# A change to a kernel

A Trainium2 kernel in raw Bass. Each change is traced through the code before it is run; then its result is given, and at the end why.

## The inputs

From the reference program:

~~~python
kernel_name = 'mk_rec_standalone_d1_rec_r8_d56f49'
~~~

The reference program's inputs, by name, type and shape:

~~~text
r_feature_vals: float32 [1024, 39]
r_feature_ids: int32 [1024, 39]
L0_rec_emb: float32 [125000, 16]
L0_rec_bias_emb: float32 [125000, 1]
L0_rec_cin_W0: float32 [200, 1521]
L0_rec_cin_b0: float32 [200]
L0_rec_cin_W1: float32 [200, 3900]
L0_rec_cin_b1: float32 [200]
L0_rec_cin_W2: float32 [200, 3900]
L0_rec_cin_b2: float32 [200]
L0_rec_dnn_W0: float32 [400, 624]
L0_rec_dnn_b0: float32 [400]
L0_rec_dnn_W1: float32 [400, 400]
L0_rec_dnn_b1: float32 [400]
L0_rec_fc_W: float32 [1, 800]
L0_rec_fc_b: float32 [1]
~~~

## The kernel

This version passes the check below.

~~~python
from contextlib import ExitStack
import concourse.bass as bass
from concourse import mybir
P = 128
BATCH = 1024
FIELDS = 39
DIM = 16
VOCAB = 125000
EMB_COLS = DIM + 1
OUTS = 200
HID = 100
DNN = 400
TILES = BATCH // P
CHUNKS = TILES * DIM
SHIFTS = FIELDS // 2 + 1
PAIRS = SHIFTS * FIELDS
X_ROW = FIELDS + SHIFTS - 1
K_LAYER = [PAIRS, HID * FIELDS, HID * FIELDS]
KT = [-(-(k + 1) // P) for k in K_LAYER]
KT_ALL = sum(KT)
COL0 = [P * sum(KT[:n]) for n in range(3)]
QUARTER = 32
H_QUARTER = HID // 4
Q_COLS = QUARTER * KT[1]
GROUP = 4
GROUPS = [-(-k // GROUP) for k in KT]
RING = 4
PIECES = [1, 4, 4]
HSPLIT = [-(-(2 * GROUP * QUARTER * j) // FIELDS) for j in range(4)] + [H_QUARTER]
WHOLE = [None, 6, 3]
assert 4 * Q_COLS == P * KT[1] == P * KT[2] and H_QUARTER * FIELDS < Q_COLS
DENSE_K = [FIELDS * DIM, DNN]
ROWS = [[P] * k for k in KT] + [[min(P, k - t) for t in range(0, k, P)] for k in DENSE_K]
SIZE = [GROUP, GROUP, GROUP, 2, GROUP]
GROUPS += [-(-len(ROWS[job]) // SIZE[job]) for job in (3, 4)]
FIRST, SECOND = 3, 4
DKT = len(ROWS[FIRST]) + len(ROWS[SECOND])
STAGE = 1000
STAGES = 8
F32 = mybir.dt.float32
F32R = mybir.dt.float32r
I32 = mybir.dt.int32
ALU = mybir.AluOpType
ACT = mybir.ActivationFunctionType
AX_X = mybir.AxisListType.X
SPLIT_GROUPS = [GROUPS[0], GROUPS[1] - 1, GROUPS[2] - 1]
STEP = sum(SPLIT_GROUPS)
LAST = CHUNKS - 1
DENSE_STEP = GROUPS[FIRST] + GROUPS[SECOND]
CIN_GROUPS = STEP * CHUNKS
assert STEP % RING == 0 and DENSE_STEP % RING == 0
def first_group(i):
    return 2 * SPLIT_GROUPS[0] + SPLIT_GROUPS[1] + STEP * (i - 1)
def dense_group(i):
    return CIN_GROUPS + GROUPS[FIRST] + DENSE_STEP * (i - 1)
SLOT = first_group(1) % RING
DENSE_SLOT = dense_group(1) % RING
def groups_of(job, c):
    return [(job, c, q) for q in range(GROUPS[job])]
def whole(job, q):
    return job in (1, 2) and q == WHOLE[job]
def splits_in(groups):
    return sum(1 for job, c, q in groups if not whole(job, q))
def step_groups(i):
    l0, l1 = groups_of(0, i + 1), groups_of(1, i)
    return l0[:1] + l1[:3] + l0[1:] + l1[3:] + groups_of(2, i - 1)
L0_DONE = 4
L1_DONE = 9
def dense_groups(i):
    return groups_of(FIRST, i) + groups_of(SECOND, i - 1)
def group_tiles(job, q):
    return range(SIZE[job] * q, min(SIZE[job] * (q + 1), len(ROWS[job])))
def group_parts(job, q):
    parts = []
    for t in group_tiles(job, q):
        at = (t % SIZE[job]) * P
        if parts and parts[-1][0] == ROWS[job][t]:
            parts[-1] = (parts[-1][0], slice(parts[-1][1].start, at + P))
        else:
            parts.append((ROWS[job][t], slice(at, at + P)))
    return parts
def weights_at(layer, t):
    before = sum(KT[n] - (GROUP if WHOLE[n] is not None else 0) for n in range(layer))
    skipped = WHOLE[layer] is not None and t >= GROUP * (WHOLE[layer] + 1)
    return (before + t - (GROUP if skipped else 0)) * 2 * OUTS
def start_groups():
    return groups_of(0, 0) + groups_of(0, 1) + groups_of(1, 0)
def is_first(c):
    return isinstance(c, int) and c == 0
def tail_groups():
    return groups_of(1, LAST) + groups_of(2, LAST - 1) + groups_of(2, LAST) + groups_of(FIRST, 0) + dense_groups(1)
def rec_kernel(nc, x_store, vals, ids, table, w0_ab, w0_ba, w1, w2, d0, d0_b, d1, d1_b, fc_w, fc_b, out):
    with ExitStack() as ctx:
        def sb(name, shape, dt):
            return ctx.enter_context(nc.sbuf_tensor(name, shape, dt))
        def sem(name):
            return ctx.enter_context(nc.semaphore(name))
        W = sb("W", [P, weights_at(2, KT[2])], F32R)
        w_whole = sb("w_whole", [P, 2, GROUP, OUTS], F32)
        x_whole = sb("x_whole", [P, 2, GROUP * P], F32)
        prods = sb("prods", [P, KT_ALL * P], F32)
        xhi = sb("xhi", [P, RING, GROUP * P], F32R)
        xlo = sb("xlo", [P, RING, GROUP * P], F32R)
        xin = sb("xin", [P, 2 * DIM * X_ROW], F32)
        xq = sb("xq", [P, 2, 4, DIM * FIELDS], F32)
        raw = sb("raw", [P, FIELDS * EMB_COLS], F32)
        val = sb("val", [P, TILES * FIELDS], F32)
        idi = sb("idi", [P, TILES * FIELDS], I32)
        idf = sb("idf", [P, TILES * FIELDS], F32)
        neg = sb("neg", [P, TILES * FIELDS], F32)
        idx = sb("idx", [P, FIELDS], I32)
        fbias = sb("fbias", [P, TILES * FIELDS], F32)
        ident = sb("ident", [P, P], F32)
        fcw = sb("fcw", [P, 2 * OUTS + DNN], F32)
        fcb = sb("fcb", [P, 1], F32)
        acc_lo = sb("acc_lo", [P, 3, OUTS], F32)
        acc_sum = sb("acc_sum", [P, 3, OUTS], F32)
        hq = [sb("h1q", [P, 4, H_QUARTER], F32), sb("h2q", [P, 4, H_QUARTER], F32)]
        spent = sb("spent", [P, 3, OUTS], F32)
        part = sb("part", [P, 3 * CHUNKS], F32)
        dense_part = sb("dense_part", [P, TILES], F32)
        sums = sb("sums", [P, 4 * TILES], F32)
        total = sb("total", [P, 3 * TILES], F32)
        score = sb("score", [P, TILES], F32)
        n0, n1 = len(ROWS[FIRST]) * DNN, len(ROWS[SECOND]) * DNN
        raw_d0 = prods[:, 0:n0].rearrange("p (k o) -> p k o", o=DNN)
        raw_d1 = prods[:, n0:n0 + n1].rearrange("p (k o) -> p k o", o=DNN)
        dense_bias = prods[:, n0 + n1:n0 + n1 + 2 * DNN]
        dense_w = W[:, 0:DKT * 2 * DNN].rearrange("p (k two o) -> p k two o", two=2, o=DNN)
        assert n0 + n1 + 2 * DNN <= COL0[2] and DKT * 2 * DNN <= weights_at(2, 0)
        dense_x = raw[:, 0:DENSE_K[0]]
        at = COL0[2]
        dense_sum = [prods[:, at:at + DNN], prods[:, at + DNN:at + 2 * DNN]]
        dense_h = prods[:, at + 2 * DNN:at + 3 * DNN]
        dense_spent = prods[:, at + 3 * DNN:at + 4 * DNN]
        def quartered_products(layer):
            return prods[:, COL0[layer]:COL0[layer] + 4 * Q_COLS].rearrange("p (q c) -> p q c", q=4)
        turn = [ctx.enter_context(nc.psum_tensor(f"turn{r}", [P, GROUP * P], F32)) for r in range(RING)]
        acc = [ctx.enter_context(nc.psum_tensor(f"acc{n}", [P, 512], F32)) for n in range(3)]
        s_small = sem("small_loaded")
        s_wwhole = sem("whole_weights_loaded")
        s_fc = sem("fc_loaded")
        s_stage = [sem(f"staged{n}") for n in range(STAGES)]
        s_wsum = sem("w0_summed")
        s_whi = sem("weights_high")
        s_wlo = sem("weights_low")
        s_pad = sem("pads_set")
        s_ident = sem("ident_set")
        s_ids = sem("ids_step")
        s_mark = sem("pool_waited")
        s_idx = sem("idx_copied")
        s_gather = sem("rows_gathered")
        s_xin = sem("inputs_scaled")
        s_xstore = sem("inputs_stored")
        s_xq = sem("inputs_quartered")
        s_prod = [sem(f"products{n}") for n in range(3)]
        s_turn = [sem(f"turned{n}") for n in range(5)]
        s_xhi = sem("x_high")
        s_xlo = sem("x_low")
        s_mm = sem("split_group_multiplied")
        s_mmw = [None, sem("whole_group1_multiplied"), sem("whole_group2_multiplied")]
        s_acclo = [sem(f"acc_low_copied{n}") for n in range(3)]
        s_acc = [sem(f"acc_summed{n}") for n in range(5)]
        s_hq = [sem("h1_quartered"), sem("h2_quartered")]
        s_dot = [sem(f"fc_dotted{n}") for n in range(3)]
        s_draw = sem("dense_raw_loaded")
        s_dwhi = sem("dense_weights_high")
        s_dwlo = sem("dense_weights_low")
        s_dx = sem("dense_x_copied")
        s_dh = sem("dense_hidden")
        s_ddot = sem("dense_dotted")
        s_fin = sem("final_step")
        s_out = sem("output_stored")
        block = ctx.enter_context(nc.Block())
        per = STAGE // OUTS
        pieces = []
        for layer, src in ((0, w0_ab), (1, w1), (2, w2)):
            for t0, t1 in ([(0, KT[0])] if layer == 0 else
                           [(0, GROUP * WHOLE[layer]), (GROUP * (WHOLE[layer] + 1), KT[layer])]):
                for t in range(t0, t1, per):
                    n = min(per, t1 - t)
                    pieces.append((src, t, weights_at(layer, t), n, "first" if layer == 0 else "whole"))
                    if layer == 0:
                        pieces.append((w0_ba, t, weights_at(layer, t), n, "second"))
        splits = [i for i, p in enumerate(pieces) if p[4] != "first"]
        def staged(i):
            return prods[:, STAGE * (i % STAGES):STAGE * (i % STAGES) + pieces[i][3] * OUTS]
        def splits_before_reuse(i):
            old = i - STAGES + (pieces[i - STAGES][4] == "first")
            return sum(1 for k in splits if k <= old)
        def split_source(i):
            return staged(i - 1 if pieces[i][4] == "second" else i).rearrange("p (k o) -> p k o", o=OUTS)
        def weight_half(i, half):
            _, _, at, n, _ = pieces[i]
            return W[:, at:at + n * 2 * OUTS].rearrange("p (k two o) -> p k two o", two=2, o=OUTS)[:, :, half, :]
        @block.sync
        def _(sp):
            sp.dma_start(idi[:], ids.rearrange("(p t) m -> p (t m)", p=P)).then_inc(s_small, 16)
            sp.dma_start(val[:], vals.rearrange("(p t) m -> p (t m)", p=P)).then_inc(s_small, 16)
            for i, (src, t, at, n, kind) in enumerate(pieces):
                if i >= STAGES:
                    sp.wait_ge(s_wlo, splits_before_reuse(i))
                sp.dma_start(staged(i).rearrange("p (k o) -> p k o", k=n),
                             src[:, t:t + n, :]).then_inc(s_stage[i % STAGES], 16)
            for n, src in ((1, w1), (2, w2)):
                sp.dma_start(w_whole[:, n - 1, :, :],
                             src[:, GROUP * WHOLE[n]:GROUP * (WHOLE[n] + 1), :]).then_inc(s_wwhole, 16)
            sp.dma_start(fcw[:], fc_w.partition_broadcast(P)).then_inc(s_fc, 16)
            sp.dma_start(fcb[:], fc_b.partition_broadcast(P)).then_inc(s_fc, 16)
            def quarter_inputs(tile, reuse):
                sp.wait_ge(s_xin, 3 * tile + 3)
                if reuse:
                    sp.wait_ge(s_prod[2], (tile - 1) * (PIECES[2] * DIM))
                sp.dma_start(x_store[bass.ds(tile * P, P), :].rearrange("p (d m) -> p d m", m=FIELDS),
                             xin[:, bass.ds((tile % 2) * (DIM * X_ROW), DIM * X_ROW)].rearrange(
                                 "p (d x) -> p d x", x=X_ROW)[:, :, 0:FIELDS]).then_inc(s_xstore, 16)
                sp.wait_ge(s_xstore, 16 * tile + 16)
                for i in range(4):
                    sp.dma_start(xq[QUARTER * i:QUARTER * (i + 1), bass.ds(tile % 2, 1), :, :].squeeze(1),
                                 x_store[bass.ds(tile * P, P), :].rearrange(
                                     "(q s) x -> s q x", q=4)).then_inc(s_xq, 16)
            quarter_inputs(0, False)
            quarter_inputs(1, False)
            with sp.Fori(2, TILES) as tile:
                quarter_inputs(tile, True)
            sp.wait_ge(s_turn[0], GROUPS[0] * CHUNKS)
            sp.wait_ge(s_turn[1], GROUPS[1] * CHUNKS)
            sp.dma_start(raw_d0, d0).then_inc(s_draw, 16)
            sp.dma_start(raw_d1, d1).then_inc(s_draw, 16)
            sp.dma_start(dense_bias[:, 0:DNN], d0_b.partition_broadcast(P)).then_inc(s_draw, 16)
            sp.dma_start(dense_bias[:, DNN:2 * DNN], d1_b.partition_broadcast(P)).then_inc(s_draw, 16)
            def load_dense(tile):
                sp.dma_start(dense_x, x_store[bass.ds(tile * P, P), :]).then_inc(s_dx, 16)
            load_dense(0)
            with sp.Fori(1, TILES) as tile:
                sp.wait_ge(s_turn[FIRST], GROUPS[FIRST] * tile)
                load_dense(tile)
            sp.wait_ge(s_fin, 6)
            sp.dma_start(out.rearrange("(p t) -> p t", p=P), score[:]).then_inc(s_out, 16)
            sp.wait_ge(s_out, 16)
        @block.gpsimd
        def _(pool):
            def waited():
                pool.sem_inc(s_mark, 1)
            def copy_idx(tile):
                nc.gpsimd.tensor_copy(idx[:], idi[:, bass.ds(tile * FIELDS, FIELDS)]).then_inc(s_idx, 1)
                pool.wait_ge(s_idx, tile + 1)
                waited()
            def gather(m):
                nc.gpsimd.indirect_dma_start(
                    out=raw[:, m * EMB_COLS:(m + 1) * EMB_COLS], out_offset=None, in_=table,
                    in_offset=bass.IndirectOffsetOnAxis(ap=idx[:, m:m + 1], axis=0)).then_inc(s_gather, 16)
            def scale(tile):
                pool.wait_ge(s_gather, tile * (16 * FIELDS) + 16 * FIELDS)
                waited()
                rows = raw[:].rearrange("p (m d) -> p d m", d=EMB_COLS)
                v = val[:, bass.ds(tile * FIELDS, FIELDS)]
                x = xin[:, bass.ds((tile % 2) * (DIM * X_ROW), DIM * X_ROW)].rearrange("p (d x) -> p d x", x=X_ROW)
                more = X_ROW - FIELDS
                nc.gpsimd.tensor_tensor(x[:, :, 0:FIELDS], rows[:, 0:DIM, :],
                                        v.unsqueeze(1).broadcast_to([P, DIM, FIELDS]), ALU.mult).then_inc(s_xin, 1)
                nc.gpsimd.tensor_tensor(x[:, :, FIELDS:X_ROW], rows[:, 0:DIM, 0:more],
                                        v[:, 0:more].unsqueeze(1).broadcast_to([P, DIM, more]),
                                        ALU.mult).then_inc(s_xin, 1)
                nc.gpsimd.tensor_tensor(fbias[:, bass.ds(tile * FIELDS, FIELDS)], rows[:, DIM, :], v,
                                        ALU.mult).then_inc(s_xin, 1)
                pool.wait_ge(s_xin, 3 * tile + 3)
                waited()
            def product0(c, tile, d, reuse):
                if reuse:
                    pool.wait_ge(s_turn[0], GROUPS[0] * c)
                    waited()
                x = xin[:, bass.ds((tile % 2) * (DIM * X_ROW) + d * X_ROW, X_ROW)]
                wrapped = bass.AP(tensor=x.tensor, offset=x.offset, ap=[list(x.ap[0]), [1, SHIFTS], [1, FIELDS]])
                nc.gpsimd.tensor_tensor(
                    prods[:, 0:PAIRS].rearrange("p (s a) -> p s a", a=FIELDS),
                    x[:, 0:FIELDS].unsqueeze(1).broadcast_to([P, SHIFTS, FIELDS]), wrapped,
                    ALU.mult).then_inc(s_prod[0], 1)
            def product(layer, c, tile, d, reuse):
                pool.wait_ge(s_hq[layer - 1], 4 * c + 4)
                waited()
                out = quartered_products(layer)
                x = xq[:].rearrange("p t q x -> p (t q) x")
                x = x[:, bass.ds((tile % 2) * 4, 4), bass.ds(d * FIELDS, FIELDS)]
                for j in range(PIECES[layer]):
                    a, b = HSPLIT[j], HSPLIT[j + 1]
                    if reuse:
                        last = min(2 * j + 3, GROUPS[layer])
                        pool.wait_ge(s_turn[layer], GROUPS[layer] * (c - 1) + last)
                        waited()
                    nc.gpsimd.tensor_tensor(
                        out[:, :, a * FIELDS:b * FIELDS].rearrange("p q (h m) -> p q h m", m=FIELDS),
                        hq[layer - 1][:, :, a:b].unsqueeze(3).broadcast_to([P, 4, b - a, FIELDS]),
                        x.unsqueeze(2).broadcast_to([P, 4, b - a, FIELDS]), ALU.mult).then_inc(s_prod[layer], 1)
            def step(k, m):
                def chunk(m):
                    return k * DIM + m, k + m // DIM, m % DIM
                product0(*chunk(m + 1), True)
                product(1, *chunk(m), True)
                product(2, *chunk(m - 1), True)
            SCALE_AT = 12
            nc.gpsimd.memset(ident[:], 0.0).then_inc(s_ident, 1)
            pool.wait_ge(s_ident, 1)
            nc.gpsimd.affine_select(out=ident[:], in_=ident[:], compare_op=ALU.not_equal, fill=1.0, base=0,
                                    pattern=[[-1, P]], channel_multiplier=1).then_inc(s_ident, 1)
            pool.wait_ge(s_ids, 4)
            copy_idx(0)
            for m in range(FIELDS):
                gather(m)
            pool.wait_ge(s_small, 32)
            scale(0)
            pool.wait_ge(s_pad, 1)
            product0(0, 0, 0, False)
            product0(1, 0, 1, True)
            pool.wait_ge(s_xq, 64)
            product(1, 0, 0, 0, False)
            product0(2, 0, 2, True)
            product(1, 1, 0, 1, True)
            product(2, 0, 0, 0, False)
            with pool.Fori(0, TILES - 1) as k:
                copy_idx(k + 1)
                for j in range(DIM):
                    for m in range(FIELDS):
                        if m * SCALE_AT // FIELDS == j:
                            gather(m)
                    if j == SCALE_AT:
                        pool.wait_ge(s_xq, 64 * k + 64)
                        scale(k + 1)
                    if j == 14:
                        pool.wait_ge(s_xq, 64 * k + 128)
                    step(k, j + 2)
            with pool.Fori(2, DIM - 1) as d:
                t = TILES - 1
                product0(d + (t * DIM + 1), t, d + 1, True)
                product(1, d + t * DIM, t, d, True)
                product(2, d + (t * DIM - 1), t, d - 1, True)
            product(1, LAST, TILES - 1, DIM - 1, True)
            product(2, LAST - 1, TILES - 1, DIM - 2, True)
            product(2, LAST, TILES - 1, DIM - 1, True)
        @block.tensor
        def _(pe):
            def turn_group(n, slot, job, c, q):
                if not (isinstance(n, int) and n < RING):
                    pe.wait_ge(s_xlo, n - (RING - 1))
                if job == 0:
                    pe.wait_ge(s_prod[0], c + 1)
                elif job == FIRST:
                    pe.wait_ge(s_dx, 16 * c + 16)
                else:
                    pe.wait_ge(s_dh, c + 1)
                src = prods if job == 0 else dense_x if job == FIRST else dense_h
                for t in group_tiles(job, q):
                    rows, at = ROWS[job][t], (t % SIZE[job]) * P
                    mm = pe.transpose(turn[slot][0:rows, at:at + P], src[:, t * P:t * P + rows], ident[:])
                mm.then_inc(s_turn[job], 1)
            def multiply_group(n, slot, job, c, q):
                if whole(job, q):
                    pe.wait_ge(s_turn[job], GROUPS[job] * c + (q + 1))
                else:
                    pe.wait_ge(s_xlo, n + 1)
                bank = acc[job] if job < 3 else acc[job - 3]
                first, last = q == 0, q == GROUPS[job] - 1
                if first and not is_first(c):
                    pe.wait_ge(s_acc[job], c)
                elif first and job >= 3:
                    pe.wait_ge(s_acc[job - 3], CHUNKS)
                    pe.wait_ge(s_dwlo, 2)
                tiles = group_tiles(job, q)
                for t in tiles:
                    start, end = first and t == tiles[0], last and t == tiles[-1]
                    rows, at = ROWS[job][t], (t % SIZE[job]) * P
                    if whole(job, q):
                        mm = pe.matmul(bank[:, 0:OUTS], x_whole[:, job - 1, at:at + P],
                                       w_whole[:, job - 1, t % GROUP, :], start=False, stop=False,
                                       skip_group_check=True)
                        continue
                    hi, lo = xhi[0:rows, slot, at:at + P], xlo[0:rows, slot, at:at + P]
                    if job < 3:
                        w = W[:, weights_at(job, t):weights_at(job, t) + 2 * OUTS]
                        pe.matmul(bank[:, 0:2 * OUTS], hi, w, start=start, stop=end, skip_group_check=True)
                        mm = pe.matmul(bank[:, 0:OUTS], lo, w[:, 0:OUTS], start=False, stop=end,
                                       skip_group_check=True)
                    else:
                        k = t if job == FIRST else len(ROWS[FIRST]) + t
                        whi, wlo = dense_w[0:rows, k, 0, :], dense_w[0:rows, k, 1, :]
                        pe.matmul(bank[:, 0:DNN], hi, whi, start=start, stop=False)
                        pe.matmul(bank[:, 0:DNN], hi, wlo, start=False, stop=False)
                        mm = pe.matmul(bank[:, 0:DNN], lo, whi, start=False, stop=end)
                mm.then_inc(s_mmw[job] if whole(job, q) else s_mm, 1)
            def run(n0, slot0, groups, ahead, fresh=False):
                following = groups + ahead
                def turn_ahead(g):
                    if g < len(following) and following[g][0] not in (1, 2):
                        before = splits_in(following[:g])
                        turn_group(n0 + before, (slot0 + before) % RING, *following[g])
                if fresh:
                    for g in range(2):
                        turn_ahead(g)
                for g in range(len(groups)):
                    turn_ahead(g + 2)
                    before = splits_in(groups[:g])
                    multiply_group(n0 + before, (slot0 + before) % RING, *groups[g])
            pe.wait_ge(s_ident, 2)
            pe.wait_ge(s_pad, 1)
            pe.wait_ge(s_wwhole, 32)
            run(0, 0, start_groups(), step_groups(1)[:2], fresh=True)
            run(first_group(1), SLOT, step_groups(1), step_groups(2)[:2])
            with pe.Fori(2, LAST - 1) as i:
                run(first_group(i), SLOT, step_groups(i), step_groups(i + 1)[:2])
            run(first_group(LAST - 1), SLOT, step_groups(LAST - 1), tail_groups()[:2])
            run(first_group(LAST), SLOT, tail_groups(), dense_groups(2)[:2])
            with pe.Fori(2, TILES - 1) as i:
                run(dense_group(i), DENSE_SLOT, dense_groups(i), dense_groups(i + 1)[:2])
            run(dense_group(TILES - 1), DENSE_SLOT, dense_groups(TILES - 1), [])
            run(dense_group(TILES), DENSE_SLOT, groups_of(SECOND, TILES - 1), [], fresh=True)
        @block.scalar
        def _(act):
            for s, i in enumerate(splits):
                if pieces[i][4] == "second":
                    act.wait_ge(s_wsum, s + 1)
                else:
                    act.wait_ge(s_stage[i % STAGES], 16 * (i // STAGES + 1))
                nc.scalar.activation(weight_half(i, 0), split_source(i), ACT.Copy).then_inc(s_whi, 1)
            def high(n, slot, job, c, q):
                act.wait_ge(s_turn[job], GROUPS[job] * c + (q + 1))
                if not (isinstance(n, int) and n < RING):
                    act.wait_ge(s_mm, n - (RING - 1))
                for rows, cols in group_parts(job, q):
                    op = nc.scalar.activation(xhi[0:rows, slot, cols], turn[slot][0:rows, cols], ACT.Copy)
                op.then_inc(s_xhi, 1)
            def low_copy(layer, c, n_last):
                act.wait_ge(s_mm, n_last + 1)
                if not is_first(c):
                    act.wait_ge(s_acc[layer], c)
                nc.scalar.activation(acc_lo[:, layer, :], acc[layer][:, OUTS:2 * OUTS],
                                     ACT.Copy).then_inc(s_acclo[layer], 1)
            def quarter(layer, c, i):
                act.wait_ge(s_acc[layer], c + 1)
                if not is_first(c):
                    act.wait_ge(s_prod[layer + 1], PIECES[layer + 1] * c)
                for q in range(4):
                    op = nc.scalar.activation(
                        hq[layer][QUARTER * i:QUARTER * (i + 1), q, :],
                        acc_sum[QUARTER * q:QUARTER * (q + 1), layer, H_QUARTER * i:H_QUARTER * (i + 1)], ACT.Relu)
                op.then_inc(s_hq[layer], 1)
            def dense_relu(tile):
                act.wait_ge(s_acc[FIRST], tile + 1)
                if not is_first(tile):
                    act.wait_ge(s_turn[SECOND], tile)
                nc.scalar.activation(dense_h, dense_sum[0], ACT.Relu).then_inc(s_dh, 1)
            def dense_split(n, src, k0):
                act.wait_ge(s_draw, 64)
                act.wait_ge(s_mm, first_group(LAST) + SPLIT_GROUPS[1])
                nc.scalar.activation(dense_w[:, k0:k0 + n, 0, :], src, ACT.Copy).then_inc(s_dwhi, 1)
            def run(n0, slot0, groups, then):
                for g in range(len(groups)):
                    if not whole(groups[g][0], groups[g][2]):
                        before = splits_in(groups[:g])
                        high(n0 + before, (slot0 + before) % RING, *groups[g])
                    for what in then.get(g, ()):
                        what()
            run(0, 0, start_groups(), {
                1: [lambda: low_copy(0, 0, 1)] + [lambda i=i: quarter(0, 0, i) for i in range(4)],
                5: [lambda: low_copy(0, 1, 3)],
                11: [lambda i=i: quarter(0, 1, i) for i in range(4)]})
            def step(i, n, second=False):
                groups = step_groups(i)
                then = {g: [] for g in range(len(groups))}
                if second:
                    then[1] += [lambda: low_copy(1, i - 1, n - 1)]
                    then[2] += [lambda k=k: quarter(1, i - 1, k) for k in range(4)]
                else:
                    then[1] += [lambda: low_copy(2, i - 2, n - 1)]
                then[L0_DONE + 2] += [lambda: low_copy(0, i + 1, n + splits_in(groups[:L0_DONE]))]
                for k in range(4):
                    then[L0_DONE + 3 + k // 2] += [lambda k=k: quarter(0, i + 1, k)]
                    then[L1_DONE + 5 + k // 2] += [lambda k=k: quarter(1, i, k)]
                then[L1_DONE + 2] += [lambda: low_copy(1, i, n + splits_in(groups[:L1_DONE]))]
                run(n, SLOT, groups, then)
            step(1, first_group(1), second=True)
            with act.Fori(2, LAST - 1) as i:
                step(i, first_group(i))
            step(LAST - 1, first_group(LAST - 1))
            n = first_group(LAST)
            tail = tail_groups()
            def last_number(g):
                return n + splits_in(tail[:g])
            run(n, SLOT, tail, {
                1: [lambda: low_copy(2, LAST - 2, n - 1)],
                9: [lambda: low_copy(1, LAST, last_number(7))],
                11: [lambda: quarter(1, LAST, 0), lambda: quarter(1, LAST, 1)],
                12: [lambda: quarter(1, LAST, 2), lambda: quarter(1, LAST, 3)],
                17: [lambda: low_copy(2, LAST - 1, last_number(15))],
                18: [lambda: dense_split(len(ROWS[FIRST]), raw_d0, 0)],
                20: [lambda: dense_split(len(ROWS[SECOND]), raw_d1, len(ROWS[FIRST]))],
                25: [lambda: low_copy(2, LAST, last_number(23))],
                28: [lambda: dense_relu(0)]})
            with act.Fori(2, TILES - 1) as i:
                run(dense_group(i), DENSE_SLOT, dense_groups(i), {0: [lambda: dense_relu(i - 1)]})
            run(dense_group(TILES - 1), DENSE_SLOT, dense_groups(TILES - 1), {0: [lambda: dense_relu(TILES - 2)]})
            dense_relu(TILES - 1)
            run(dense_group(TILES), DENSE_SLOT, groups_of(SECOND, TILES - 1), {})
        @block.vector
        def _(dve):
            dve.wait_ge(s_small, 32)
            nc.vector.tensor_copy(idf[:], idi[:]).then_inc(s_ids, 1)
            dve.wait_ge(s_ids, 1)
            nc.vector.tensor_scalar(neg[:], idf[:], 0.0, float(VOCAB), ALU.is_lt, ALU.mult).then_inc(s_ids, 1)
            dve.wait_ge(s_ids, 2)
            nc.vector.tensor_tensor(idf[:], idf[:], neg[:], ALU.add).then_inc(s_ids, 1)
            dve.wait_ge(s_ids, 3)
            nc.vector.tensor_scalar(idi[:], idf[:], 0.0, float(VOCAB - 1), ALU.max, ALU.min).then_inc(s_ids, 1)
            for s, i in enumerate(splits):
                if pieces[i][4] == "second":
                    for k in (i - 1, i):
                        dve.wait_ge(s_stage[k % STAGES], 16 * (k // STAGES + 1))
                    nc.vector.tensor_tensor(staged(i - 1), staged(i - 1), staged(i), ALU.add).then_inc(s_wsum, 1)
                dve.wait_ge(s_whi, s + 1)
                nc.vector.tensor_tensor(weight_half(i, 1), split_source(i), weight_half(i, 0).bitcast(F32),
                                        ALU.subtract).then_inc(s_wlo, 1)
            dve.wait_ge(s_wlo, len(splits))
            for layer in range(3):
                if layer == 0:
                    nc.vector.memset(prods[:, PAIRS:PAIRS + 1], 1.0)
                    nc.vector.memset(prods[:, PAIRS + 1:KT[0] * P], 0.0)
                else:
                    pad, one = quartered_products(layer), H_QUARTER * FIELDS
                    nc.vector.memset(pad[:, :, one:one + 1], 1.0)
                    last = nc.vector.memset(pad[:, :, one + 1:Q_COLS], 0.0)
            last.then_inc(s_pad, 1)
            dve.wait_ge(s_fc, 32)
            def turn_group(n, slot, layer, c, q):
                dve.wait_ge(s_prod[layer], PIECES[layer] * c + (q // 2 + 1))
                tiles = len(group_tiles(layer, q))
                if whole(layer, q):
                    if not is_first(c):
                        dve.wait_ge(s_mmw[layer], c)
                    place = x_whole[:, layer - 1, 0:tiles * P]
                else:
                    dve.wait_ge(s_xlo, n - (RING - 1))
                    place = turn[slot][:, 0:tiles * P]
                at = group_tiles(layer, q)[0] * QUARTER
                src = quartered_products(layer)[:, :, at:at + tiles * QUARTER]
                nc.vector.transpose(place.rearrange("p (t q s) -> p t q s", q=4, s=QUARTER),
                                    src.rearrange("p q (t k) -> p t q k", k=QUARTER)).then_inc(s_turn[layer], 1)
            def low(n, slot, job, c, q):
                dve.wait_ge(s_xhi, n + 1)
                for rows, cols in group_parts(job, q):
                    op = nc.vector.tensor_tensor(xlo[0:rows, slot, cols], turn[slot][0:rows, cols],
                                                 xhi[0:rows, slot, cols].bitcast(F32), ALU.subtract)
                op.then_inc(s_xlo, 1)
            def add(layer, c):
                dve.wait_ge(s_acclo[layer], c + 1)
                if not is_first(c):
                    dve.wait_ge(s_dot[layer], c)
                    if layer < 2:
                        dve.wait_ge(s_hq[layer], 4 * c)
                nc.vector.tensor_tensor(acc_sum[:, layer, :], acc[layer][:, 0:OUTS], acc_lo[:, layer, :],
                                        ALU.add).then_inc(s_acc[layer], 1)
            def dot(layer, c):
                o, f, n = ((HID, 0, HID), (HID, HID, HID), (0, 2 * HID, OUTS))[layer]
                dve.wait_ge(s_acc[layer], c + 1)
                nc.vector.scalar_tensor_tensor(
                    out=spent[:, layer, 0:n], in0=acc_sum[:, layer, o:o + n], scalar=0.0, in1=fcw[:, f:f + n],
                    op0=ALU.max, op1=ALU.mult,
                    accum_out=part[:, bass.ds(c + layer * CHUNKS, 1)]).then_inc(s_dot[layer], 1)
            def dense_add(layer, tile):
                last = dense_group(tile) + 2 if layer == 0 else dense_group(tile + 1) + 3
                if layer == 0 and is_first(tile):
                    last = CIN_GROUPS + 2
                dve.wait_ge(s_mm, last + 1)
                if not is_first(tile):
                    if layer == 0:
                        dve.wait_ge(s_dh, tile)
                    else:
                        dve.wait_ge(s_ddot, tile)
                nc.vector.tensor_tensor(dense_sum[layer], acc[layer][:, 0:DNN],
                                        dense_bias[:, layer * DNN:(layer + 1) * DNN],
                                        ALU.add).then_inc(s_acc[FIRST + layer], 1)
            def dense_dot(tile):
                dve.wait_ge(s_acc[SECOND], tile + 1)
                nc.vector.scalar_tensor_tensor(
                    out=dense_spent, in0=dense_sum[1], scalar=0.0, in1=fcw[:, 2 * OUTS:2 * OUTS + DNN],
                    op0=ALU.max, op1=ALU.mult,
                    accum_out=dense_part[:, bass.ds(tile, 1)]).then_inc(s_ddot, 1)
            def dense_split(s, n, src, k0):
                dve.wait_ge(s_dwhi, s + 1)
                nc.vector.tensor_tensor(dense_w[:, k0:k0 + n, 1, :], src, dense_w[:, k0:k0 + n, 0, :].bitcast(F32),
                                        ALU.subtract).then_inc(s_dwlo, 1)
            def run(n0, slot0, groups, then, ahead=()):
                following = groups + list(ahead)
                for g in range(len(groups)):
                    if g + 2 < len(following) and following[g + 2][0] in (1, 2):
                        before = splits_in(following[:g + 2])
                        turn_group(n0 + before, (slot0 + before) % RING, *following[g + 2])
                    if not whole(groups[g][0], groups[g][2]):
                        before = splits_in(groups[:g])
                        low(n0 + before, (slot0 + before) % RING, *groups[g])
                    for what in then.get(g, ()):
                        what()
            run(0, 0, start_groups(), {
                1: [lambda: add(0, 0), lambda: dot(0, 0)],
                5: [lambda: add(0, 1), lambda: dot(0, 1)]}, step_groups(1)[:2])
            def step(i, n, second=False, last=False):
                ahead = tail_groups()[:2] if last else step_groups(i + 1)[:2]
                run(n, SLOT, step_groups(i), {
                    1: [(lambda: add(1, i - 1)) if second else (lambda: add(2, i - 2))],
                    2: [(lambda: dot(1, i - 1)) if second else (lambda: dot(2, i - 2))],
                    L0_DONE + 2: [lambda: add(0, i + 1)],
                    L0_DONE + 3: [lambda: dot(0, i + 1)],
                    L1_DONE + 2: [lambda: add(1, i)],
                    L1_DONE + 3: [lambda: dot(1, i)]}, ahead)
            step(1, first_group(1), second=True)
            with dve.Fori(2, LAST - 1) as i:
                step(i, first_group(i))
            step(LAST - 1, first_group(LAST - 1), last=True)
            run(first_group(LAST), SLOT, tail_groups(), {
                1: [lambda: add(2, LAST - 2)],
                2: [lambda: dot(2, LAST - 2)],
                9: [lambda: add(1, LAST)],
                10: [lambda: dot(1, LAST)],
                17: [lambda: add(2, LAST - 1)],
                18: [lambda: dot(2, LAST - 1), lambda: dense_split(0, len(ROWS[FIRST]), raw_d0, 0)],
                20: [lambda: dense_split(1, len(ROWS[SECOND]), raw_d1, len(ROWS[FIRST]))],
                25: [lambda: add(2, LAST)],
                26: [lambda: dot(2, LAST)],
                28: [lambda: dense_add(0, 0)]})
            def dense_step(i):
                run(dense_group(i), DENSE_SLOT, dense_groups(i), {
                    0: [lambda: dense_add(0, i - 1)],
                    1: [lambda: dense_add(1, i - 2), lambda: dense_dot(i - 2)]})
            with dve.Fori(2, TILES - 1) as i:
                dense_step(i)
            dense_step(TILES - 1)
            dense_add(0, TILES - 1)
            dense_add(1, TILES - 2)
            dense_dot(TILES - 2)
            run(dense_group(TILES), DENSE_SLOT, groups_of(SECOND, TILES - 1), {})
            n = dense_group(TILES)
            dve.wait_ge(s_mm, n + 1)
            dve.wait_ge(s_ddot, TILES - 1)
            nc.vector.tensor_tensor(dense_sum[1], acc[1][:, 0:DNN], dense_bias[:, DNN:2 * DNN],
                                    ALU.add).then_inc(s_acc[SECOND], 1)
            dense_dot(TILES - 1)
            for layer in range(3):
                dve.wait_ge(s_dot[layer], CHUNKS)
            dve.wait_ge(s_xin, 3 * TILES)
            nc.vector.tensor_reduce(sums[:, 0:3 * TILES], part[:].rearrange("p (n d) -> p n d", d=DIM),
                                    AX_X, ALU.add).then_inc(s_fin, 1)
            nc.vector.tensor_reduce(sums[:, 3 * TILES:4 * TILES], fbias[:].rearrange("p (t m) -> p t m", m=FIELDS),
                                    AX_X, ALU.add).then_inc(s_fin, 1)
            dve.wait_ge(s_fin, 2)
            T = TILES
            nc.vector.tensor_tensor(total[:, 0:T], sums[:, 0:T], sums[:, T:2 * T], ALU.add).then_inc(s_fin, 1)
            nc.vector.tensor_tensor(total[:, T:2 * T], sums[:, 2 * T:3 * T], sums[:, 3 * T:4 * T],
                                    ALU.add).then_inc(s_fin, 1)
            dve.wait_ge(s_fin, 4)
            nc.vector.tensor_tensor(total[:, 2 * T:3 * T], total[:, 0:T], total[:, T:2 * T], ALU.add).then_inc(s_fin, 1)
            dve.wait_ge(s_fin, 5)
            dve.wait_ge(s_ddot, TILES)
            nc.vector.scalar_tensor_tensor(out=score[:], in0=total[:, 2 * T:3 * T], scalar=fcb[:, 0:1],
                                           in1=dense_part[:], op0=ALU.add, op1=ALU.add).then_inc(s_fin, 1)
def kernel(**inputs):
    import numpy as np
    import concourse.bacc as bacc
    from concourse.bass_utils import run_bass_kernel_spmd
    a = {k: np.asarray(v) for k, v in inputs.items()}
    def rows_to_tiles(rows, tiles):
        full = np.zeros((tiles * P, rows.shape[1]), np.float32)
        full[:rows.shape[0]] = rows
        return np.ascontiguousarray(full.reshape(tiles, P, -1).transpose(1, 0, 2))
    w0 = a["L0_rec_cin_W0"]
    field = np.arange(FIELDS)
    left = np.tile(field, SHIFTS)
    right = (left + np.repeat(np.arange(SHIFTS), FIELDS)) % FIELDS
    ab = np.concatenate([w0[:, left * FIELDS + right].T, a["L0_rec_cin_b0"][None]])
    ba = np.zeros((PAIRS, OUTS), np.float32)
    ba[FIELDS:] = w0[:, right[FIELDS:] * FIELDS + left[FIELDS:]].T
    def quartered_rows(n):
        used = H_QUARTER * FIELDS
        full = np.zeros((4, Q_COLS, OUTS), np.float32)
        full[:, :used] = a[f"L0_rec_cin_W{n}"].T.reshape(4, used, OUTS)
        full[0, used] = a[f"L0_rec_cin_b{n}"]
        return np.ascontiguousarray(
            full.reshape(4, KT[n], QUARTER, OUTS).transpose(0, 2, 1, 3).reshape(P, KT[n], OUTS))
    d0 = a["L0_rec_dnn_W0"].reshape(DNN, FIELDS, DIM).transpose(2, 1, 0).reshape(DIM * FIELDS, DNN)
    arrays = {
        "vals": a["r_feature_vals"],
        "ids": a["r_feature_ids"],
        "table": np.concatenate([a["L0_rec_emb"], a["L0_rec_bias_emb"]], axis=1),
        "w0_ab": rows_to_tiles(ab, KT[0]),
        "w0_ba": rows_to_tiles(ba, KT[0]),
        "w1": quartered_rows(1),
        "w2": quartered_rows(2),
        "d0": rows_to_tiles(d0, len(ROWS[FIRST])),
        "d0_b": a["L0_rec_dnn_b0"],
        "d1": rows_to_tiles(a["L0_rec_dnn_W1"].T, len(ROWS[SECOND])),
        "d1_b": a["L0_rec_dnn_b1"],
        "fc_w": a["L0_rec_fc_W"].reshape(-1),
        "fc_b": a["L0_rec_fc_b"],
    }
    nc = bacc.Bacc("TRN2", target_bir_lowering=False, num_devices=1)
    args = [nc.dram_tensor(n, v.shape, mybir.dt.from_np(v.dtype), kind="ExternalInput").ap()
            for n, v in arrays.items()]
    args.append(nc.dram_tensor("scores", (BATCH,), F32, kind="ExternalOutput").ap())
    x_store = nc.dram_tensor("x_store", (BATCH, DIM * FIELDS), F32, kind="Internal").ap()
    rec_kernel(nc, x_store, *args)
    r = run_bass_kernel_spmd(nc, [{n: np.ascontiguousarray(v) for n, v in arrays.items()}], core_ids=[0])
    return r.results[0]["scores"]
~~~

## The check

Each version is built for the chip and then run in the instruction-level simulator with its race detector on. The run must end, and the outputs must be finite and agree with the reference within bounds. A version can fail by a data race, a semaphore race, a deadlock, NaN or inf, wrong values, a read of memory that it has not written, or a refusal by the build. The simulator fills memory that was never written with NaN and refuses most reads of bytes that still belong to an earlier tile. The race detector takes semaphore waits and drains, with what follows from them, as order. Queue order serves between TensorE's matmuls and transposes, except in the row-tile case below; on another engine it does not order a compute instruction's write after an earlier compute instruction's read, whatever the distance. It also counts as data races, when nothing orders them, two engines on one PSUM bank and 32-partition quadrant, reads included; two matmuls from different row tiles of one tiling mode into one bank and quadrant; and two Pool instructions in which different Q7 cores both read or both write the same 16 partitions, the cores being counted from each operand's start partition. A wait on an engine's compute instruction covers its earlier compute instructions. Most reads of SBUF or PSUM bytes last written under another tensor's name are refused, padding included.

## Change 1, to the kernel above

~~~diff
--- before.py
+++ after.py
@@ -66,6 +66,7 @@
     return l0[:1] + l1[:3] + l0[1:] + l1[3:] + groups_of(2, i - 1)
 L0_DONE = 4
 L1_DONE = 9
+LOW_AT = 1
 def dense_groups(i):
     return groups_of(FIRST, i) + groups_of(SECOND, i - 1)
 def group_tiles(job, q):
@@ -113,8 +114,8 @@
         ident = sb("ident", [P, P], F32)
         fcw = sb("fcw", [P, 2 * OUTS + DNN], F32)
         fcb = sb("fcb", [P, 1], F32)
-        acc_lo = sb("acc_lo", [P, 3, OUTS], F32)
-        acc_sum = sb("acc_sum", [P, 3, OUTS], F32)
+        ident_r = sb("ident_r", [P, P], F32R)
+        acc_lo = sb("acc_lo", [P, 3, OUTS], F32R)
         hq = [sb("h1q", [P, 4, H_QUARTER], F32), sb("h2q", [P, 4, H_QUARTER], F32)]
         spent = sb("spent", [P, 3, OUTS], F32)
         part = sb("part", [P, 3 * CHUNKS], F32)
@@ -146,6 +147,7 @@
         s_wlo = sem("weights_low")
         s_pad = sem("pads_set")
         s_ident = sem("ident_set")
+        s_ident_r = sem("ident_r_set")
         s_ids = sem("ids_step")
         s_mark = sem("pool_waited")
         s_idx = sem("idx_copied")
@@ -160,7 +162,7 @@
         s_mm = sem("split_group_multiplied")
         s_mmw = [None, sem("whole_group1_multiplied"), sem("whole_group2_multiplied")]
         s_acclo = [sem(f"acc_low_copied{n}") for n in range(3)]
-        s_acc = [sem(f"acc_summed{n}") for n in range(5)]
+        s_acc = [sem(f"acc_whole{n}") for n in range(5)]
         s_hq = [sem("h1_quartered"), sem("h2_quartered")]
         s_dot = [sem(f"fc_dotted{n}") for n in range(3)]
         s_draw = sem("dense_raw_loaded")
@@ -361,9 +363,15 @@
                 bank = acc[job] if job < 3 else acc[job - 3]
                 first, last = q == 0, q == GROUPS[job] - 1
                 if first and not is_first(c):
-                    pe.wait_ge(s_acc[job], c)
+                    if job >= 3:
+                        pe.wait_ge(s_acc[job], c)
+                    else:
+                        pe.wait_ge(s_dot[job], c)
+                        if job < 2:
+                            pe.wait_ge(s_hq[job], 4 * c)
                 elif first and job >= 3:
-                    pe.wait_ge(s_acc[job - 3], CHUNKS)
+                    pe.wait_ge(s_dot[job - 3], CHUNKS)
+                    pe.wait_ge(s_hq[job - 3], 4 * CHUNKS)
                     pe.wait_ge(s_dwlo, 2)
                 tiles = group_tiles(job, q)
                 for t in tiles:
@@ -387,7 +395,11 @@
                         pe.matmul(bank[:, 0:DNN], hi, wlo, start=False, stop=False)
                         mm = pe.matmul(bank[:, 0:DNN], lo, whi, start=False, stop=end)
                 mm.then_inc(s_mmw[job] if whole(job, q) else s_mm, 1)
-            def run(n0, slot0, groups, ahead, fresh=False):
+            def add_low(layer, c):
+                pe.wait_ge(s_acclo[layer], c + 1)
+                pe.matmul(acc[layer][:, 0:OUTS], ident_r[:], acc_lo[:, layer, :], start=False, stop=True,
+                          skip_group_check=True).then_inc(s_acc[layer], 1)
+            def run(n0, slot0, groups, ahead, then, fresh=False):
                 following = groups + ahead
                 def turn_ahead(g):
                     if g < len(following) and following[g][0] not in (1, 2):
@@ -400,21 +412,31 @@
                     turn_ahead(g + 2)
                     before = splits_in(groups[:g])
                     multiply_group(n0 + before, (slot0 + before) % RING, *groups[g])
+                    if g in then:
+                        add_low(*then[g])
             pe.wait_ge(s_ident, 2)
             pe.wait_ge(s_pad, 1)
             pe.wait_ge(s_wwhole, 32)
-            run(0, 0, start_groups(), step_groups(1)[:2], fresh=True)
-            run(first_group(1), SLOT, step_groups(1), step_groups(2)[:2])
+            pe.wait_ge(s_ident_r, 1)
+            run(0, 0, start_groups(), step_groups(1)[:2], {1: (0, 0), 5: (0, 1)}, fresh=True)
+            def step(i, last=False):
+                run(first_group(i), SLOT, step_groups(i), (tail_groups() if last else step_groups(i + 1))[:2],
+                    {LOW_AT: (1, 0) if is_first(i - 1) else (2, i - 2), L0_DONE + LOW_AT + 1: (0, i + 1),
+                     L1_DONE + LOW_AT + 1: (1, i)})
+            step(1)
             with pe.Fori(2, LAST - 1) as i:
-                run(first_group(i), SLOT, step_groups(i), step_groups(i + 1)[:2])
-            run(first_group(LAST - 1), SLOT, step_groups(LAST - 1), tail_groups()[:2])
-            run(first_group(LAST), SLOT, tail_groups(), dense_groups(2)[:2])
+                step(i)
+            step(LAST - 1, last=True)
+            run(first_group(LAST), SLOT, tail_groups(), dense_groups(2)[:2],
+                {LOW_AT: (2, LAST - 2), 8 + LOW_AT: (1, LAST), 16 + LOW_AT: (2, LAST - 1), 24 + LOW_AT: (2, LAST)})
             with pe.Fori(2, TILES - 1) as i:
-                run(dense_group(i), DENSE_SLOT, dense_groups(i), dense_groups(i + 1)[:2])
-            run(dense_group(TILES - 1), DENSE_SLOT, dense_groups(TILES - 1), [])
-            run(dense_group(TILES), DENSE_SLOT, groups_of(SECOND, TILES - 1), [], fresh=True)
+                run(dense_group(i), DENSE_SLOT, dense_groups(i), dense_groups(i + 1)[:2], {})
+            run(dense_group(TILES - 1), DENSE_SLOT, dense_groups(TILES - 1), [], {})
+            run(dense_group(TILES), DENSE_SLOT, groups_of(SECOND, TILES - 1), [], {}, fresh=True)
         @block.scalar
         def _(act):
+            act.wait_ge(s_ident, 2)
+            nc.scalar.activation(ident_r[:], ident[:], ACT.Copy).then_inc(s_ident_r, 1)
             for s, i in enumerate(splits):
                 if pieces[i][4] == "second":
                     act.wait_ge(s_wsum, s + 1)
@@ -441,7 +463,7 @@
                 for q in range(4):
                     op = nc.scalar.activation(
                         hq[layer][QUARTER * i:QUARTER * (i + 1), q, :],
-                        acc_sum[QUARTER * q:QUARTER * (q + 1), layer, H_QUARTER * i:H_QUARTER * (i + 1)], ACT.Relu)
+                        acc[layer][QUARTER * q:QUARTER * (q + 1), H_QUARTER * i:H_QUARTER * (i + 1)], ACT.Relu)
                 op.then_inc(s_hq[layer], 1)
             def dense_relu(tile):
                 act.wait_ge(s_acc[FIRST], tile + 1)
@@ -549,19 +571,11 @@
                     op = nc.vector.tensor_tensor(xlo[0:rows, slot, cols], turn[slot][0:rows, cols],
                                                  xhi[0:rows, slot, cols].bitcast(F32), ALU.subtract)
                 op.then_inc(s_xlo, 1)
-            def add(layer, c):
-                dve.wait_ge(s_acclo[layer], c + 1)
-                if not is_first(c):
-                    dve.wait_ge(s_dot[layer], c)
-                    if layer < 2:
-                        dve.wait_ge(s_hq[layer], 4 * c)
-                nc.vector.tensor_tensor(acc_sum[:, layer, :], acc[layer][:, 0:OUTS], acc_lo[:, layer, :],
-                                        ALU.add).then_inc(s_acc[layer], 1)
             def dot(layer, c):
                 o, f, n = ((HID, 0, HID), (HID, HID, HID), (0, 2 * HID, OUTS))[layer]
                 dve.wait_ge(s_acc[layer], c + 1)
                 nc.vector.scalar_tensor_tensor(
-                    out=spent[:, layer, 0:n], in0=acc_sum[:, layer, o:o + n], scalar=0.0, in1=fcw[:, f:f + n],
+                    out=spent[:, layer, 0:n], in0=acc[layer][:, o:o + n], scalar=0.0, in1=fcw[:, f:f + n],
                     op0=ALU.max, op1=ALU.mult,
                     accum_out=part[:, bass.ds(c + layer * CHUNKS, 1)]).then_inc(s_dot[layer], 1)
             def dense_add(layer, tile):
@@ -599,30 +613,23 @@
                     for what in then.get(g, ()):
                         what()
             run(0, 0, start_groups(), {
-                1: [lambda: add(0, 0), lambda: dot(0, 0)],
-                5: [lambda: add(0, 1), lambda: dot(0, 1)]}, step_groups(1)[:2])
+                1: [lambda: dot(0, 0)],
+                5: [lambda: dot(0, 1)]}, step_groups(1)[:2])
             def step(i, n, second=False, last=False):
                 ahead = tail_groups()[:2] if last else step_groups(i + 1)[:2]
                 run(n, SLOT, step_groups(i), {
-                    1: [(lambda: add(1, i - 1)) if second else (lambda: add(2, i - 2))],
                     2: [(lambda: dot(1, i - 1)) if second else (lambda: dot(2, i - 2))],
-                    L0_DONE + 2: [lambda: add(0, i + 1)],
                     L0_DONE + 3: [lambda: dot(0, i + 1)],
-                    L1_DONE + 2: [lambda: add(1, i)],
                     L1_DONE + 3: [lambda: dot(1, i)]}, ahead)
             step(1, first_group(1), second=True)
             with dve.Fori(2, LAST - 1) as i:
                 step(i, first_group(i))
             step(LAST - 1, first_group(LAST - 1), last=True)
             run(first_group(LAST), SLOT, tail_groups(), {
-                1: [lambda: add(2, LAST - 2)],
                 2: [lambda: dot(2, LAST - 2)],
-                9: [lambda: add(1, LAST)],
                 10: [lambda: dot(1, LAST)],
-                17: [lambda: add(2, LAST - 1)],
                 18: [lambda: dot(2, LAST - 1), lambda: dense_split(0, len(ROWS[FIRST]), raw_d0, 0)],
                 20: [lambda: dense_split(1, len(ROWS[SECOND]), raw_d1, len(ROWS[FIRST]))],
-                25: [lambda: add(2, LAST)],
                 26: [lambda: dot(2, LAST)],
                 28: [lambda: dense_add(0, 0)]})
             def dense_step(i):
~~~

### Trace

1. The hunks, in order.
- Constant `LOW_AT = 1` is added.
- `acc_sum` (SBUF, 3×200 F32) goes, `ident_r` [128,128] F32R comes, and `acc_lo` becomes F32R.
- Semaphore `s_ident_r` is added, and `s_acc` gets new label strings.
- `multiply_group` has new waits before reopening bank `acc[job]`: `s_dot[job]` and `s_hq[job]`, with the dense first wait changed likewise.
- PE gains `add_low(layer, c)`, a matmul of `ident_r` by `acc_lo` into `acc[layer][:, 0:OUTS]` that increments `s_acc[layer]`. `run` gains `then`.
- PE start, step, tail and dense runs are rewritten with positions for `add_low`.
- ACT writes `ident_r` first.
- `quarter` on ACT reads PSUM `acc[layer]` instead of `acc_sum`.
- DVE loses `add`, and `dot` reads PSUM `acc[layer]`.
- The `add` entries leave DVE's `then` tables.

2. Constants. `PAIRS` = 20·39 = 780, so `KT[0]` = ceil(781/128) = 7 and `GROUPS[0]` = 2. K = 3900 gives `KT` = 31 and 8 groups for layers 1 and 2. `SPLIT_GROUPS` = [2, 7, 7] and `STEP` = 16. `first_group(1)` = 4+7 = 11. SBUF change per partition: −2400 bytes for `acc_sum`, +512 for `ident_r`. Space shrinks.

3. Is `ident_r` written before use? ACT does `act.wait_ge(s_ident, 2)` and then the Copy with `.then_inc(s_ident_r, 1)`. PE does `pe.wait_ge(s_ident_r, 1)` before its first `run`. Pool raises `s_ident` to 2 without waiting on ACT. This closes, with no cycle.

4. Is the new matmul legal? Both operands are F32R in SBUF, and K = 128, M = 128, N = 200, inside one 2 KiB bank. `start=False` adds where the written bits are set. The chunk's `start=True` matmul wrote columns 0:400 of all quadrants and later ones added to them, so columns 0:200 accumulate. The identity gives low + high part, the sum that `add` used to form. Rounding `acc_lo` to F32R touches only the product with the low weights, a small term. Values close.

5. Is `low_copy` ordered against PE on its bank? For chunk 0 of layer 0, `low_copy(0, 0, 1)` waits `s_mm` ≥ 2, then increments `s_acclo[0]`. PE at g=1, after `multiply_group` of group (0,0,1), runs `add_low(0, 0)`, which waits `s_acclo[0]` ≥ 1. ACT's copy is complete before PE writes. Closed. ACT reaches it after `high` of groups 0 and 1, which PE has already transposed, so there is no cycle here.

6. `dot` legality: `in0=acc[layer][:, o:o + n]` is the only PSUM tensor, `in1=fcw` is SBUF, and the output is SBUF. VectorE may take one PSUM tensor input, so this is legal. `quarter` reads 32-partition blocks of PSUM on ScalarE and writes SBUF, also legal.

7. Who reads `acc[0]` after `add_low(0, 0)`? ACT, in the start run at key 1, behind `low_copy(0, 0, 1)`: `quarter(0, 0, i)` for i = 0..3. Its waits are `act.wait_ge(s_acc[layer], c + 1)`, i.e. `s_acc[0]` ≥ 1, with nothing more because `is_first(0)`. Four activations per call read `acc[0]` partitions 0:32, 32:64, 64:96 and 96:128. DVE, in the start run at key 1: `dot(0, 0)` waits `s_acc[0]` ≥ 1 and reads `acc[0][:, 100:200]` on all 128 partitions.

8. Does anything order those two? `quarter` never waits on `s_dot`. `dot` never waits on `s_hq`. Indirectly: the last wait DVE passed before `dot(0, 0)` was `s_xhi` ≥ 2 in `low(1)`, and ACT raises that before `quarter`. ACT's waits between `high(1)` and `quarter` are `s_mm` ≥ 2 and `s_acc[0]` ≥ 1, both met before `dot`. DVE's next ACT dependent waits, `s_prod[1]` ≥ 1 (through Pool's wait on `s_hq[0]`) and `s_xhi` ≥ 3, come after `dot`. So the one increment from `add_low` releases both engines onto the same bank and quadrants. The PSUM page of the Trainium skill says that a ScalarE read with a VectorE read on one bank × quadrant collides, disjoint columns included; the check counts reads too. In the former code both read `acc_sum` in SBUF, where this did not matter. This is a bank conflict, on chunk 0, on every schedule.

9. Do later chunks escape? A middle step i has `dot(0, i + 1)` at DVE key 7 and `quarter(0, i + 1, k)` at ACT keys 7 and 8. The `quarter` waits are `s_acc[0]` ≥ i+2 and `s_prod[1]` ≥ 4(i+1), neither covering `dot` of this chunk. The same fault repeats. Layer 2 has no `quarter`, so it is free of it.

10. The reopening waits on PE. Start, g=2, group (0,1,0): waits `s_dot[0]` ≥ 1 and `s_hq[0]` ≥ 4; `add_low(0, 0)` was issued at g=1, so both can be met. Step 1: `step_groups(1)` begins (0,2,0), (1,1,0), (1,1,1). At g=0 the waits are `s_dot[0]` ≥ 2 and `s_hq[0]` ≥ 8; `add_low(0, 1)` came at g=5 of the start run, so these can be met.

11. Step 1, g=1, group (1,1,0): q = 0 and c = 1, so PE waits `s_dot[1]` ≥ 1 and `s_hq[1]` ≥ 4. `dot(1, 0)` waits `s_acc[1]` ≥ 1. The only incrementer of `s_acc[1]` is `add_low(1, ·)`, and the first is `LOW_AT: (1, 0)` at g=1, issued after `multiply_group(g=1)` in `run`. PE waits for what stands behind it in its own queue: a deadlock. Formerly `add(1, 0)` was on DVE and did not sit behind PE's wait.

12. Would steady steps hang too? At step 2, g=1, the wait is for `s_dot[1]` ≥ 2, whose `add_low(1, 1)` is at key 11 of step 1, ahead of it. Layer 2's (2, i−2) at key 1 precedes its reopening at g=10 and later. Only step 1 has the cycle.

13. Weighing. Two faults are certain: the unordered ACT and DVE reads of bank `acc[0]` in the start run (step 8), and PE's self-wait in step 1 (step 11). The start run executes first, and both readers are released by the same increment, so the bank conflict is met well before the hang. A detector that reported only after a completed run would give the deadlock instead, which is the lesser possibility. The forecast is a data race on PSUM bank `acc[0]` between `quarter(0, 0, ·)` and `dot(0, 0)`.

Verdict before the run: it fails with a data race (chance of passing: 2 in 100).

### Result

The version failed with a data race.

~~~text
PsumBankConflict: PSUM bank conflict (core 0): Activation READ(acc0) and the earlier DVE READ(acc0) both use PSUM bank 4, partitions 0-31, and nothing orders them: the earlier instruction is DVE instruction #29 and engine Activation is only synchronized with DVE instructions through #28.
Prior Instruction I-3621 : DVE TensorScalarPtr wait:S[acc_whole0]>=1 out=[dt.float32@spent_set:[[600, 128], [1, 100]], dt.float32@part_set:[[384, 128], [1, 1]]] in=[dt.float32@acc0_set+100:[[512, 128], [1, 100]], 0, dt.float32@fcw_set:[[800, 128], [1, 100]]] op0=AluOpType.max reverse0=False op1=AluOpType.mult reverse1=False apply_transpose=False is_tensor_scalar_addr=False is_scalar_tensor_tensor=True is_tensor_tensor_scan=False negate_second_output=False  update:S[fc_dotted0]++1
Current Instruction I-2873 : ACT Activation wait:S[acc_whole0]>=1 out=[dt.float32@h1q_set:[[100, 32], [1, 25]]] in=[dt.float32@acc0_set:[[512, 32], [1, 25]], 0, 1, 0] func=ActivationFunctionType.Relu 
~~~

## Trying a fix

Step 8 found it: `DVE` #29 is `dot(0, 0)`, the Activation is `quarter(0, 0, 0)`, both released by `acc_whole0` ≥ 1. `quarter` needs `s_dot[layer]`. Step 11's self-wait also needs mending, and the tail repeats it: group 16 waits `s_dot[2]` ≥ `LAST`, while `add_low(2, LAST - 1)` stands at 17.

~~~diff
--- before.py
+++ after.py
@@ -422,5 +422,6 @@
             def step(i, last=False):
                 run(first_group(i), SLOT, step_groups(i), (tail_groups() if last else step_groups(i + 1))[:2],
-                    {LOW_AT: (1, 0) if is_first(i - 1) else (2, i - 2), L0_DONE + LOW_AT + 1: (0, i + 1),
+                    {0 if is_first(i - 1) else LOW_AT: (1, 0) if is_first(i - 1) else (2, i - 2),
+                     L0_DONE + LOW_AT + 1: (0, i + 1),
                      L1_DONE + LOW_AT + 1: (1, i)})
             step(1)
@@ -429,5 +430,5 @@
             step(LAST - 1, last=True)
             run(first_group(LAST), SLOT, tail_groups(), dense_groups(2)[:2],
-                {LOW_AT: (2, LAST - 2), 8 + LOW_AT: (1, LAST), 16 + LOW_AT: (2, LAST - 1), 24 + LOW_AT: (2, LAST)})
+                {LOW_AT: (2, LAST - 2), 8 + LOW_AT: (1, LAST), 15: (2, LAST - 1), 24 + LOW_AT: (2, LAST)})
             with pe.Fori(2, TILES - 1) as i:
                 run(dense_group(i), DENSE_SLOT, dense_groups(i), dense_groups(i + 1)[:2], {})
@@ -459,4 +460,5 @@
             def quarter(layer, c, i):
                 act.wait_ge(s_acc[layer], c + 1)
+                act.wait_ge(s_dot[layer], c + 1)
                 if not is_first(c):
                     act.wait_ge(s_prod[layer + 1], PIECES[layer + 1] * c)
~~~

Every `quarter` now follows the `dot` of its chunk, whose own waits need only `high` calls that ACT issues earlier. In step 1 `add_low(1, 0)` comes at 0, before group 1 reopens its bank; in the tail it comes at 15, before group 16. ACT reaches the copies at keys 1 and 17 with `s_mm` already high enough, so no new cycle appears. The remaining risk is an unseen order or the F32R matmul itself; a pass is likely. Chance of passing: 86 in 100.

The patched version passed the check.

The pass confirms that with the three edits no conflict is reported and no hang occurs; the patched version was not run on a chip. It cures all three places and gives up any start of `quarter` before its chunk's `dot`. No run tested either `add_low` move alone. The forecast's "need only `high` calls" is false: `dot` waits `s_acc[layer]`, so it also needs PE's `add_low` and, before that, ACT's `low_copy`. Nor is `s_mm` sure to be high enough when ACT reaches the copies at keys 1 and 17: ACT may have to wait there, but PE issues the matmuls that raise `s_mm` ahead of the matching `add_low`, so no cycle follows.

## Why change 1 failed

The rule in the stated check is that two engines may not use one bank and 32-partition quadrant when nothing orders them, reads included; the PSUM page of the Trainium skill says that they may not use it at once, reads included. The earlier kernel was protected because `add` copied the sum to `acc_sum` in SBUF, which both readers then used.

A chip is exposed as well: the PSUM page gives ScalarE-read with VectorE-read on one bank and quadrant as a measured error, with mostly wrong data when they overlap, and here one increment starts both. Not run on a chip.

The trace in hindsight. Steps 7 and 8 decided it: they named the two readers, the shared increment and bank `acc[0]`, as the message does.

Step 12 is false: "Only step 1 has the cycle". In the tail, g=16 is (2, LAST, 0) and waits `s_dot[2]` ≥ 127. That needs `dot(2, LAST - 1)`, whose `add_low` stood at `16 + LOW_AT` = 17, behind it on PE.

The step 11 cycle recounts as right. Neither hang is shown by a run, since the conflict came first in the failing version. The patched version moves both calls ahead of the waits, to 0 and 15, and ran to its end. The result settles that the conflict is reported before any hang.

To carry over. When an SBUF copy is removed so that ScalarE and VectorE read the PSUM bank itself in a shared 32-partition quadrant, check that waits, direct or through other engines, order the two readers even if both only read. Then check, in the prologue, the steady steps and the tail, that no new wait stands in its engine's queue ahead of an instruction that it needs, directly or through other engines.
